# A change to a kernel

A Trainium2 kernel in Tile for eight cores. Each change is traced through the code before it is run; then its result is given, and at the end why.

## The inputs

From the reference program:

~~~python
kernel_name = 'mk_pixart_resid_d1_seqx_r4_dd5409'
~~~

The reference program's inputs, by name, type and shape, before any split over the cores:

~~~text
x: bfloat16 [8, 256, 256]
cond_1024: bfloat16 [8, 256]
ctx_1024: bfloat16 [8, 256, 256]
L0_xcond_q_mu: bfloat16 [1, 1, 256]
L0_xcond_q_logsig: bfloat16 [1, 1, 256]
L0_xcond_lnkv_g: bfloat16 [256]
L0_xcond_lnkv_b: bfloat16 [256]
L0_xcond_lnq_g: bfloat16 [256]
L0_xcond_lnq_b: bfloat16 [256]
L0_xcond_lnm_g: bfloat16 [256]
L0_xcond_lnm_b: bfloat16 [256]
L0_xcond_lnp_g: bfloat16 [256]
L0_xcond_lnp_b: bfloat16 [256]
L0_xcond_wk: bfloat16 [256, 256]
L0_xcond_bk: bfloat16 [256]
L0_xcond_wv: bfloat16 [256, 256]
L0_xcond_bv: bfloat16 [256]
L0_xcond_wq: bfloat16 [256, 256]
L0_xcond_bq: bfloat16 [256]
L0_xcond_wu: bfloat16 [256, 256]
L0_xcond_bu: bfloat16 [256]
L0_xcond_w1: bfloat16 [256, 256]
L0_xcond_b1: bfloat16 [256]
L0_xcond_w2: bfloat16 [256, 256]
L0_xcond_b2: bfloat16 [256]
L0_ffn_W_fc: bfloat16 [1024, 256]
L0_ffn_ln_w: bfloat16 [1024]
L0_ffn_ln_b: bfloat16 [1024]
L0_ffn_W_proj: bfloat16 [256, 1024]
~~~

## The kernel

This version passes the check below.

~~~python
import contextlib
import math
import concourse.bass as bass
import concourse.tile as tile
from concourse import mybir
from concourse.replica_groups import get_dma_mask_from_physical
from concourse.libnrt import PhysicalAddress, logical_to_physical_core_id
BF = mybir.dt.bfloat16
F32 = mybir.dt.float32
ALU = mybir.AluOpType
ACT = mybir.ActivationFunctionType
AX = mybir.AxisListType
ENG = mybir.EngineType
X = "L0_xcond_"
D = 256
H = 1024
LN_EPS = 1e-5
EXP_SET = "natural_log_exp_and_others"
VA = ["q_logsig", "q_mu", "lnkv_g", "lnkv_b", "bk"]
VB = ["bv", "bu", "lnp_b", "lnp_g", "lnm_g", "lnm_b", "b1", "b2", "cond"]
def _bf16_floor(v):
    m, e = math.frexp(v)
    return math.ldexp(math.floor(m * 256) / 256, e)
EPS_A = _bf16_floor(math.sqrt(D * LN_EPS))
EPS_B = math.sqrt(D * LN_EPS - EPS_A * EPS_A)
EPS_HI = _bf16_floor(LN_EPS)
EPS_LO = LN_EPS - EPS_HI
def input_shard_spec():
    b = ("core_a", "core_b", "hbm")
    return {"x": (b, None, None), "cond_1024": (b, None), "ctx_1024": (b, None, None)}
def kernel(tc, ins, outs):
    nc = tc.nc
    V, S, T, G = nc.vector, nc.scalar, nc.tensor, nc.gpsimd
    out = outs[0]
    with contextlib.ExitStack() as es:
        sb = es.enter_context(tc.sbuf_pool(name="sb", bufs=1))
        wk_ = es.enter_context(tc.sbuf_pool(name="work", bufs=2))
        ps = es.enter_context(tc.psum_pool(name="ps", bufs=1))
        recv = [sb.tile([128, 8, D], BF, name=f"recv{c}") for c in range(2)]
        def bank(tag, shape, dt=F32, name=None):
            return ps.tile(shape, dt, tag=tag, name=name or tag)
        def pc(ap):
            return ap.rearrange("(c p) d -> p c d", p=128)
        def load(q, name, ap, shape):
            t = sb.tile(shape, BF, name=name)
            q.dma_start(out=t[:], in_=ap)
            return t
        def w_in(name):
            return pc(ins[X + name][:, :])
        def vrow(q, t, i, n):
            if n == "cond":
                a = ins["cond_1024"][0:1, :]
            elif n.startswith("q_"):
                a = ins[X + n][0, 0:1, :]
            else:
                a = ins[X + n][:].unsqueeze(0)
            q.dma_start(out=t[i:i + 1, :], in_=a)
        vA = sb.tile([len(VA), D], BF, name="vA")
        vB = sb.tile([len(VB), D], BF, name="vB")
        ctx = load(nc.sync, "ctx", pc(ins["ctx_1024"][0]), [128, 2, D])
        x = load(nc.scalar, "x", pc(ins["x"][0]), [128, 2, D])
        wq = load(nc.sync, "wq", w_in("wq"), [128, 2, D])
        wk = load(nc.scalar, "wk", w_in("wk"), [128, 2, D])
        S.preload_act_table_set(EXP_SET)
        vrow(nc.gpsimd, vA, 2, "lnkv_g")
        lnqg = sb.tile([128, 2], BF, name="lnqg")
        nc.sync.dma_start(out=lnqg[:], in_=ins[X + "lnq_g"][:].rearrange("(c p) -> p c", p=128))
        vrow(nc.gpsimd, vA, 3, "lnkv_b")
        vrow(nc.gpsimd, vA, 4, "bk")
        vrow(nc.sync, vA, 0, "q_logsig")
        vrow(nc.sync, vA, 1, "q_mu")
        ident = sb.tile([128, 128], BF, name="ident")
        G.memset(ident[:], 0.0)
        G.affine_select(out=ident[:], in_=ident[:], compare_op=ALU.not_equal, fill=1.0,
                        base=0, pattern=[[-1, 128]], channel_multiplier=1)
        P = sb.tile([128, 2, D], BF, name="P")
        G.memset(P[:], -1.0 / D)
        for c in range(2):
            G.affine_select(out=P[:, c, :], in_=P[:, c, :], compare_op=ALU.not_equal, fill=1.0 - 1.0 / D,
                            base=c * 128, pattern=[[-1, D]], channel_multiplier=1)
        wv = load(nc.sync, "wv", w_in("wv"), [128, 2, D])
        wu = load(nc.sync, "wu", w_in("wu"), [128, 2, D])
        for i, n in enumerate(VB):
            vrow(nc.gpsimd, vB, i, n)
        w1 = load(nc.sync, "w1", w_in("w1"), [128, 2, D])
        w2 = load(nc.sync, "w2", w_in("w2"), [128, 2, D])
        lnv = sb.tile([16, 128], BF, name="lnv")
        nc.gpsimd.dma_start(out=lnv[0:8, :], in_=ins["L0_ffn_ln_w"][:].rearrange("(a b) -> a b", b=128))
        nc.gpsimd.dma_start(out=lnv[8:16, :], in_=ins["L0_ffn_ln_b"][:].rearrange("(a b) -> a b", b=128))
        wfc = load(nc.sync, "wfc", pc(ins["L0_ffn_W_fc"][:, :]), [128, 8, D])
        wpj = load(nc.sync, "wpj", pc(ins["L0_ffn_W_proj"][:, :]), [128, 2, H])
        def const(name, shape, val, dt=BF, eng=G):
            t = sb.tile(shape, dt, name=name)
            eng.memset(t[:], val)
            return t
        man = es.enter_context(contextlib.ExitStack())
        man.enter_context(tc.manual_schedule(engines={ENG.Activation, ENG.PE, ENG.DVE}))
        wz = const("wz", [128, 512], 0.0, BF, V)
        for r in recv:
            V.memset(r[:], 0.0)
        cc = es.enter_context(tc.collective(
            replica_groups=[list(range(8))], shared_outs=[recv[0][:], recv[1][:]], sems=2))
        warm = bank("b2", [128, 512], F32, "warm")
        for _ in range(8):
            T.matmul(warm[:], wz[:, 0:128], wz[:], start=True, stop=True)
        eps_ln = const("eps_ln", [128, 1], LN_EPS, F32, V)
        eps_d = const("eps_d", [128, 1], D * LN_EPS, F32, V)
        phalf = const("phalf", [128, 2], 0.5, F32)
        nhalf = const("nhalf", [128, 2], -0.5, F32)
        onesf = const("onesf", [128, 128], 1.0, F32)
        ones = const("ones", [128, 128], 1.0)
        ones1 = ones[0:1, :]
        eh = const("eh", [128, 1], 1.0 / H)
        ep2 = sb.tile([1, 2], BF, name="ep2")
        G.memset(ep2[:, 0:1], EPS_HI)
        G.memset(ep2[:, 1:2], EPS_LO)
        identf = sb.tile([128, 128], F32, name="identf")
        G.tensor_copy(identf[:], ident[:])
        def power(dst, src, e):
            G.tensor_tensor(out=dst, in0=src, in1=e[:, 0:dst.shape[-1]], op=ALU.pow)
        def stats2(srcs, name):
            st = sb.tile([128, 2, 6], F32, name=f"st_{name}")
            mv = sb.tile([128, 2, 2], F32, name=f"mv_{name}")
            for c in range(2):
                V.bn_stats(out=st[:, c, :], in_=srcs[c])
            for c in range(2):
                V.bn_aggr(out=mv[:, c, :], in_=st[:, c, :])
            return mv
        def rstd2(mv, name, bias, scale=1.0):
            r = sb.tile([128, 2], F32, name=f"r_{name}")
            S.activation(out=r[:], in_=mv[:, :, 1], func=ACT.Ln, bias=bias[:], scale=scale)
            S.activation(out=r[:], in_=r[:], func=ACT.Exp, scale=-0.5)
            return r
        mvc = stats2([ctx[:, 0, :], ctx[:, 1, :]], "ctx")
        rctx = rstd2(mvc, "ctx", eps_ln)
        mvx = stats2([x[:, 0, :], x[:, 1, :]], "x")
        rx = rstd2(mvx, "x", eps_ln)
        xhT_p = bank("b0", [128, 2, D], BF, "xhT_p")
        for c in range(2):
            xh = wk_.tile([128, D], BF, name="xh", tag="xh")
            V.tensor_scalar(out=xh[:], in0=ctx[:, c, :], scalar1=mvc[:, c, 0:1], scalar2=rctx[:, c:c + 1],
                            op0=ALU.subtract, op1=ALU.mult)
            for d in range(2):
                T.transpose(xhT_p[:, d, c * 128:(c + 1) * 128], xh[:, d * 128:(d + 1) * 128], ident[:])
        def transpose_w(w, tag, name):
            p = bank(tag, [128, 2, D], BF, name + "_p")
            for a in range(2):
                for b in range(2):
                    T.transpose(p[:, b, a * 128:(a + 1) * 128], w[:, a, b * 128:(b + 1) * 128], ident[:])
            t = sb.tile([128, 2, D], BF, name=name)
            V.tensor_copy(t[:], p[:])
            return t
        wqg = sb.tile([128, 2, D], BF, name="wqg")
        for c in range(2):
            V.tensor_scalar(out=wqg[:, c, :], in0=wq[:, c, :], scalar1=lnqg[:, c:c + 1], scalar2=256.0,
                            op0=ALU.mult, op1=ALU.mult)
        wqT_p = bank("b2", [128, 2, D], F32, "wqT_p")
        for k in range(2):
            for c in range(2):
                T.matmul(wqT_p[:, k, :], wqg[:, c, k * 128:(k + 1) * 128], P[:, c, :], start=c == 0, stop=c == 1)
        wqT = sb.tile([128, 2, D], BF, name="wqT")
        S.copy(out=wqT[:], in_=wqT_p[:])
        wkT = transpose_w(wk, "b1", "wkT")
        def columns(t, names, tag):
            p = bank(tag, [128, 2, 16], BF, t.name + "col_p")
            n = len(names)
            for d in range(2):
                T.transpose(p[:, d, 0:n], t[:, d * 128:(d + 1) * 128], ident[0:n, 0:n])
            cb = sb.tile([128, 2, n], BF, name=t.name + "colb")
            V.tensor_copy(cb[:], p[:, :, 0:n])
            cf = sb.tile([128, 2, n], F32, name=t.name + "colf")
            V.tensor_copy(cf[:], cb[:])
            return cb, cf
        colA, colAf = columns(vA, VA, "b4")
        colB = colBf = None
        def CB(n, d):
            t, i = (colA, VA.index(n)) if n in VA else (colB, VB.index(n))
            return t[:, d, i:i + 1]
        def C(n, d):
            t, i = (colAf, VA.index(n)) if n in VA else (colBf, VB.index(n))
            return t[:, d, i:i + 1]
        def rowb(psum, n, start, stop):
            t, names = (vA, VA) if n in VA else (vB, VB)
            i = names.index(n)
            T.matmul(psum, ident[0:len(names), i:i + 1].to_broadcast([len(names), 128]), t[:, :], start=start, stop=stop)
        rows_p = bank("b5", [128, 2, D], F32, "rows_p")
        rowb(rows_p[:, 0, :], "q_logsig", True, True)
        rowb(rows_p[:, 1, :], "q_mu", True, True)
        eB = sb.tile([128, D], BF, name="eB")
        S.activation(out=eB[:], in_=rows_p[:, 0, :], func=ACT.Exp)
        s0 = []
        for c in range(2):
            xn = wk_.tile([128, D], BF, name="xn", tag="xn")
            V.tensor_scalar(out=xn[:], in0=x[:, c, :], scalar1=mvx[:, c, 0:1], scalar2=rx[:, c:c + 1],
                            op0=ALU.subtract, op1=ALU.mult)
            V.tensor_tensor(out=xn[:], in0=xn[:], in1=eB[:], op=ALU.mult)
            s = sb.tile([128, D], BF, name=f"s0{c}")
            V.tensor_tensor(out=s[:], in0=xn[:], in1=rows_p[:, 1, :], op=ALU.add)
            s0.append(s)
        def bias_col(w, vec, tag, name):
            p = bank(tag, [128, 2], F32, name + "_p")
            for k in range(2):
                for c in range(2):
                    T.matmul(p[:, k:k + 1], w[:, c, k * 128:(k + 1) * 128], CB("lnkv_b", c), start=c == 0, stop=c == 1)
            t = sb.tile([128, 2], BF, name=name)
            for k in range(2):
                V.tensor_scalar(out=t[:, k:k + 1], in0=p[:, k:k + 1], scalar1=C(vec, k), scalar2=None, op0=ALU.add)
            return t
        bkc = bias_col(wk, "bk", "b4", "bkc")
        xhT = sb.tile([128, 2, D], BF, name="xhT")
        V.tensor_copy(xhT[:], xhT_p[:])
        M_p = bank("b3", [128, 2, D], F32, "M_p")
        for c in range(2):
            for k in range(2):
                T.matmul(M_p[:, c, :], wkT[:, k, c * 128:(c + 1) * 128], wqT[:, k, :], start=k == 0, stop=k == 1)
        M = sb.tile([128, 2, D], BF, name="M")
        S.activation(out=M[:, 0, :], in_=M_p[:, 0, :], func=ACT.Identity, scale=C("lnkv_g", 0))
        V.tensor_scalar(out=M[:, 1, :], in0=M_p[:, 1, :], scalar1=C("lnkv_g", 1), scalar2=None, op0=ALU.mult)
        bA_p = bank("b4", [128, 2], F32, "bA_p")
        for d in range(2):
            for k in range(2):
                T.matmul(bA_p[:, d:d + 1], wqT[:, k, d * 128:(d + 1) * 128], bkc[:, k:k + 1], start=k == 0, stop=k == 1)
        bA = sb.tile([128, 2], F32, name="bA")
        V.tensor_copy(bA[:], bA_p[:])
        mvs = stats2([s0[0][:], s0[1][:]], "s0")
        rs0 = rstd2(mvs, "s0", eps_d, float(D))
        s0T_p = bank("b6", [128, 2, D], BF, "s0T_p")
        s0T = sb.tile([128, 2, D], BF, name="s0T")
        for c in range(2):
            sn = wk_.tile([128, D], BF, name="sn", tag="sn")
            V.tensor_scalar(out=sn[:], in0=s0[c][:], scalar1=mvs[:, c, 0:1], scalar2=rs0[:, c:c + 1],
                            op0=ALU.subtract, op1=ALU.mult)
            for d in range(2):
                T.transpose(s0T_p[:, d, c * 128:(c + 1) * 128], sn[:, d * 128:(d + 1) * 128], ident[:])
        V.tensor_copy(s0T[:], s0T_p[:])
        A_p = bank("b0", [128, 2, D], F32, "A_p")
        for d in range(2):
            for c in range(2):
                T.matmul(A_p[:, d, :], M[:, c, d * 128:(d + 1) * 128], xhT[:, c, :], start=c == 0, stop=c == 1)
        A = sb.tile([128, 2, D], BF, name="A")
        S.activation(out=A[:, 0, :], in_=A_p[:, 0, :], func=ACT.Identity, bias=bA[:, 0:1])
        V.tensor_scalar(out=A[:, 1, :], in0=A_p[:, 1, :], scalar1=bA[:, 1:2], scalar2=None, op0=ALU.add)
        L_p = bank("b7", [128, 2, D], F32, "L_p")
        for n in range(2):
            for d in range(2):
                T.matmul(L_p[:, n, :], A[:, d, n * 128:(n + 1) * 128], s0T[:, d, :], start=d == 0, stop=d == 1)
        wvT = transpose_w(wv, "b1", "wvT")
        colB, colBf = columns(vB, VB, "b4")
        G_p = bank("b2", [128, 2, D], F32, "G_p")
        for d in range(2):
            for k in range(2):
                T.matmul(G_p[:, d, :], wu[:, k, d * 128:(d + 1) * 128], wvT[:, k, :], start=k == 0, stop=k == 1)
        Gt = sb.tile([128, 2, D], BF, name="Gt")
        S.copy(out=Gt[:], in_=G_p[:])
        bvc = bias_col(wv, "bv", "b4", "bvc")
        bvu_p = bank("b4", [128, 2], F32, "bvu_p")
        for d in range(2):
            for k in range(2):
                T.matmul(bvu_p[:, d:d + 1], wu[:, k, d * 128:(d + 1) * 128], bvc[:, k:k + 1], start=k == 0, stop=k == 1)
        bvu = sb.tile([128, 2], BF, name="bvu")
        for d in range(2):
            V.tensor_scalar(out=bvu[:, d:d + 1], in0=bvu_p[:, d:d + 1], scalar1=C("bu", d), scalar2=C("lnp_b", d),
                            op0=ALU.add, op1=ALU.add)
        Wvu_p = bank("b3", [128, 2, D], F32, "Wvu_p")
        for c in range(2):
            for d in range(2):
                T.matmul(Wvu_p[:, c, :], Gt[:, d, c * 128:(c + 1) * 128], P[:, d, :], start=d == 0, stop=d == 1)
        Wvu = sb.tile([128, 2, D], BF, name="Wvu")
        S.activation(out=Wvu[:, 0, :], in_=Wvu_p[:, 0, :], func=ACT.Identity, scale=C("lnkv_g", 0))
        V.tensor_scalar(out=Wvu[:, 1, :], in0=Wvu_p[:, 1, :], scalar1=C("lnkv_g", 1), scalar2=None, op0=ALU.mult)
        VU_p = bank("b1", [128, 2, D], F32, "VU_p")
        for n in range(2):
            for d in range(2):
                T.matmul(VU_p[:, n, :], bvu[:, d:d + 1].to_broadcast([128, 128]), P[:, d, :], start=d == 0, stop=False)
            for c in range(2):
                T.matmul(VU_p[:, n, :], xhT[:, c, n * 128:(n + 1) * 128], Wvu[:, c, :], start=False, stop=c == 1)
        VU1 = sb.tile([128, 2, D + 1], BF, name="VU1")
        G.memset(VU1[:, :, D:D + 1], 1.0)
        S.copy(out=VU1[:, 0, 0:D], in_=VU_p[:, 0, :])
        V.tensor_copy(VU1[:, 1, 0:D], VU_p[:, 1, :])
        bpcB_p = bank("b5", [128, D], F32, "bpcB_p")
        for d in range(2):
            T.matmul(bpcB_p[:], CB("lnp_b", d).to_broadcast([128, 128]), P[:, d, :], start=d == 0, stop=d == 1)
        bpcB = sb.tile([128, D], F32, name="bpcB")
        S.copy(out=bpcB[:], in_=bpcB_p[:])
        prev = []
        for c in range(2):
            pv = wk_.tile([128, D], F32, name=f"prev{c}", tag=f"prev{c}")
            V.scalar_tensor_tensor(out=pv[:], in0=s0[c][:], scalar=mvs[:, c, 0:1], in1=bpcB[:],
                                   op0=ALU.subtract, op1=ALU.subtract)
            prev.append(pv)
        W1s = sb.tile([128, 2, D], BF, name="W1s")
        for c in range(2):
            V.tensor_scalar(out=W1s[:, c, :], in0=w1[:, c, :], scalar1=C("lnm_g", c), scalar2=16.0,
                            op0=ALU.mult, op1=ALU.mult)
        b1B_p = bank("b4", [128, D], F32, "b1B_p")
        for d in range(2):
            T.matmul(b1B_p[:], CB("lnm_b", d).to_broadcast([128, 128]), w1[:, d, :], start=d == 0, stop=False)
        rowb(b1B_p[:], "b1", False, True)
        b1B = sb.tile([128, D], F32, name="b1B")
        S.copy(out=b1B[:], in_=b1B_p[:])
        Ap = sb.tile([128, 2, D], BF, name="Ap")
        Pgs = sb.tile([128, 2, D], BF, name="Pgs")
        for d in range(2):
            V.tensor_scalar(out=Ap[:, d, :], in0=A[:, d, :], scalar1=C("lnp_g", d), scalar2=None, op0=ALU.mult)
            V.tensor_scalar(out=Pgs[:, d, :], in0=P[:, d, :], scalar1=C("lnp_g", d), scalar2=16.0,
                            op0=ALU.mult, op1=ALU.mult)
        w2T = transpose_w(w2, "b5", "w2T")
        cc_p = bank("b4", [128, 2], F32, "cc_p")
        for d in range(2):
            for c in range(2):
                T.matmul(cc_p[:, d:d + 1], P[:, c, d * 128:(d + 1) * 128], CB("lnp_b", c), start=c == 0, stop=c == 1)
        bpc = sb.tile([128, 2], F32, name="bpc")
        V.tensor_copy(bpc[:], cc_p[:])
        gl = sb.tile([128, 2, 2], BF, name="gl")
        bp2 = sb.tile([128, 2], BF, name="bp2")
        for d in range(2):
            V.tensor_scalar(out=gl[:, d, 0:1], in0=C("lnp_g", d), scalar1=bpc[:, d:d + 1], scalar2=32.0 / D,
                            op0=ALU.mult, op1=ALU.mult)
            V.tensor_scalar(out=gl[:, d, 1:2], in0=C("lnp_g", d), scalar1=16.0 / D, scalar2=None, op0=ALU.mult)
            V.tensor_scalar(out=bp2[:, d:d + 1], in0=bpc[:, d:d + 1], scalar1=bpc[:, d:d + 1], scalar2=1.0 / D,
                            op0=ALU.mult, op1=ALU.mult)
        v2_p = bank("b4", [128, 2], F32, "v2_p")
        for d in range(2):
            T.matmul(v2_p[:, 0:1], ones[:], bp2[:, d:d + 1], start=d == 0, stop=d == 1)
        for d in range(2):
            T.matmul(v2_p[:, 1:2], ones[:], CB("lnp_b", d), start=d == 0, stop=d == 1)
        v2e = sb.tile([128, 1], F32, name="v2e")
        V.tensor_scalar(out=v2e[:], in0=v2_p[:, 0:1], scalar1=LN_EPS, scalar2=None, op0=ALU.add)
        mxb = sb.tile([128, 2], F32, name="mxb")
        for c in range(2):
            V.tensor_scalar(out=mxb[:, c:c + 1], in0=v2_p[:, 1:2], scalar1=1.0 / D, scalar2=mvx[:, c, 0:1],
                            op0=ALU.mult, op1=ALU.add)
        glP_p = bank("b4", [128, 2, 2], F32, "glP_p")
        for d in range(2):
            for c in range(2):
                T.matmul(glP_p[:, d, :], P[:, c, d * 128:(d + 1) * 128], gl[:, c, :], start=c == 0, stop=c == 1)
        glP = sb.tile([128, 2, 2], BF, name="glP")
        V.tensor_copy(glP[:], glP_p[:])
        PPg_p = bank("b6", [128, 2, D], F32, "PPg_p")
        for d in range(2):
            for c in range(2):
                T.matmul(PPg_p[:, d, :], P[:, c, d * 128:(d + 1) * 128], Pgs[:, c, :], start=c == 0, stop=c == 1)
        PPg = sb.tile([128, 2, D], BF, name="PPg")
        S.copy(out=PPg[:], in_=PPg_p[:])
        PAp_p = bank("b3", [128, 2, D], F32, "PAp_p")
        for d in range(2):
            for c in range(2):
                T.matmul(PAp_p[:, d, :], P[:, c, d * 128:(d + 1) * 128], Ap[:, c, :], start=c == 0, stop=c == 1)
        PAp = sb.tile([128, 2, D], BF, name="PAp")
        S.copy(out=PAp[:], in_=PAp_p[:])
        def w2_times(rhs, dst, tag, name):
            p = bank(tag, [128, 2, D], F32, name + "_p")
            for j in range(2):
                for d in range(2):
                    T.matmul(p[:, j, :], w2T[:, d, j * 128:(j + 1) * 128], rhs[:, d, :], start=d == 0, stop=d == 1)
            S.copy(out=dst, in_=p[:])
        NY = D + 4
        w2y = sb.tile([128, 2, NY], BF, name="w2y")
        G.memset(w2y[:, :, D:D + 2], 0.0)
        w2_times(P, w2y[:, :, 0:D], "b5", "w2c")
        w2l_p = bank("b4", [128, 2, 2], F32, "w2l_p")
        for j in range(2):
            for d in range(2):
                T.matmul(w2l_p[:, j, :], w2T[:, d, j * 128:(j + 1) * 128], glP[:, d, :], start=d == 0, stop=d == 1)
        V.tensor_copy(w2y[:, :, D + 2:NY], w2l_p[:])
        w2g = sb.tile([128, 2, D], BF, name="w2g")
        w2_times(PPg, w2g[:], "b6", "w2g")
        W2A = sb.tile([128, 2, D], BF, name="W2A")
        w2_times(PAp, W2A[:], "b3", "W2A")
        br_p = bank("b4", [1, NY], F32, "br_p")
        for i, n in enumerate(("b2", "cond")):
            for d in range(2):
                T.matmul(br_p[:, 0:D], CB(n, d), P[:, d, :], start=i == 0 and d == 0, stop=i == 1 and d == 1)
        for i, n in enumerate(("b2", "cond")):
            for d in range(2):
                T.matmul(br_p[:, D + 2:NY], CB(n, d), glP[:, d, :], start=i == 0 and d == 0, stop=i == 1 and d == 1)
        ybr = sb.tile([1, NY], BF, name="ybr")
        V.memset(ybr[:, D:D + 1], EPS_A)
        V.memset(ybr[:, D + 1:D + 2], EPS_B)
        V.tensor_copy(ybr[:, 0:D], br_p[:, 0:D])
        V.tensor_copy(ybr[:, D + 2:NY], br_p[:, D + 2:NY])
        gr_p = bank("b5", [1, 2, D], F32, "gr_p")
        for c in range(2):
            for i, n in enumerate(("b2", "cond")):
                for d in range(2):
                    T.matmul(gr_p[:, c, :], CB(n, d), PPg[:, d, :], start=i == 0 and d == 0, stop=i == 1 and d == 1)
        ygr = sb.tile([1, 2, D], BF, name="ygr")
        V.tensor_copy(ygr[:], gr_p[:])
        bl_p = bank("b4", [128, 2], F32, "bl_p")
        for n_ in range(2):
            for i, n in enumerate(("b2", "cond")):
                for d in range(2):
                    T.matmul(bl_p[:, n_:n_ + 1], PAp[:, d, n_ * 128:(n_ + 1) * 128], CB(n, d),
                             start=i == 0 and d == 0, stop=i == 1 and d == 1)
        bl = sb.tile([128, 2], F32, name="bl")
        V.tensor_copy(bl[:], bl_p[:])
        cB_p = bank("b6", [128, D], F32, "cB_p")
        for d in range(2):
            T.matmul(cB_p[:], CB("lnp_b", d).to_broadcast([128, 128]), A[:, d, :], start=d == 0, stop=d == 1)
        cBh = sb.tile([128, D], BF, name="cBh")
        S.mul(out=cBh[:], in_=cB_p[:], mul=1.0 / 16)
        cBl = sb.tile([128, D], BF, name="cBl")
        V.scalar_tensor_tensor(out=cBl[:], in0=cB_p[:], scalar=1.0 / 16, in1=cBh[:], op0=ALU.mult, op1=ALU.subtract)
        xbc = sb.tile([128, 2, D], F32, name="xbc")
        for c in range(2):
            V.scalar_tensor_tensor(out=xbc[:, c, :], in0=x[:, c, :], scalar=mvx[:, c, 0:1], in1=bpcB[:],
                                   op0=ALU.subtract, op1=ALU.add)
        NW = float(D * H)
        nident = sb.tile([128, 128], BF, name="nident")
        V.tensor_scalar(out=nident[:], in0=ident[:], scalar1=-1.0, scalar2=None, op0=ALU.mult)
        tn_cols = sb.tile([128, 2], BF, name="tn_cols")
        G.memset(tn_cols[:, 0:1], 2.0)
        G.memset(tn_cols[:, 1:2], -1.0)
        lncolb = sb.tile([128, 16], BF, name="lncolb")
        WfT = sb.tile([128, 2, H], BF, name="WfT")
        WpT = sb.tile([128, 8, D], BF, name="WpT")
        WpS = sb.tile([128, 8, D + 2], BF, name="WpS")
        G.memset(WpS[:, :, D:D + 1], -1.0 / H)
        G.memset(WpS[:, :, D + 1:D + 2], 1.0 / H)
        c12 = sb.tile([128, 2, D], F32, name="c12")
        xb2 = sb.tile([128, 2, D], F32, name="xb2")
        queues = {"D": [], "P": [], "A": []}
        done = set()
        def step(eng, key, deps, fn):
            queues[eng].append((key, deps, fn))
        def fill(D_=0, P_=0, A_=0):
            for q, k in (("D", D_), ("P", P_), ("A", A_)):
                while k and queues[q] and all(d in done for d in queues[q][0][1]):
                    key, _, fn = queues[q].pop(0)
                    fn()
                    done.add(key)
                    k -= 1
        def ternary_steps(w, nm):
            flat = w[:].rearrange("p a b -> p (a b)")
            ab = sb.tile([128, 4, 512], BF, name=nm + "_ab")
            pos = sb.tile([128, 4, 512], BF, name=nm + "_pos")
            neg = sb.tile([128, 4, 512], BF, name=nm + "_neg")
            th = sb.tile([128, 3], F32, name=nm + "_t")
            st = {}
            def relu(i):
                V.tensor_scalar(out=ab[:, i, :], in0=flat[:, i * 512:(i + 1) * 512], scalar1=0.0, scalar2=None, op0=ALU.max)
            def sums(i):
                if i == 0:
                    st["p"] = bank("b2", [128, 2], F32, nm + "_s")
                for k in range(4):
                    T.matmul(st["p"][:, 0:1], ab[:, i, k * 128:(k + 1) * 128], tn_cols[:, 0:1],
                             start=i == 0 and k == 0, stop=False)
                    T.matmul(st["p"][:, 0:1], flat[:, i * 512 + k * 128:i * 512 + (k + 1) * 128], tn_cols[:, 1:2],
                             start=False, stop=i == 3 and k == 3)
            def col():
                V.tensor_copy(th[:, 2:3], st["p"][:, 0:1])
            def tot():
                T.matmul(st["p"][:, 1:2], onesf[:], th[:, 2:3], start=True, stop=True)
            def thr():
                V.tensor_scalar(out=th[:, 0:1], in0=st["p"][:, 1:2], scalar1=0.5 / NW, scalar2=0.5e-6, op0=ALU.mult, op1=ALU.add)
                V.tensor_scalar(out=th[:, 1:2], in0=st["p"][:, 1:2], scalar1=-0.5 / NW, scalar2=-0.5e-6, op0=ALU.mult, op1=ALU.add)
            def cmp(i, s):
                dst, op = (pos, ALU.is_gt) if s == 0 else (neg, ALU.is_lt)
                V.tensor_scalar(out=dst[:, i, :], in0=flat[:, i * 512:(i + 1) * 512], scalar1=th[:, s:s + 1], scalar2=None, op0=op)
            for i in range(4):
                step("D", f"{nm}r{i}", [], lambda i=i: relu(i))
                step("P", f"{nm}s{i}", [f"{nm}r{i}"], lambda i=i: sums(i))
            step("D", f"{nm}col", [f"{nm}s3"], col)
            step("P", f"{nm}tot", [f"{nm}col"], tot)
            step("D", f"{nm}thr", [f"{nm}tot"], thr)
            for i in range(4):
                for s_ in range(2):
                    step("D", f"{nm}c{i}{s_}", [f"{nm}thr"], lambda i=i, s_=s_: cmp(i, s_))
            return pos[:].rearrange("p a b -> p (a b)"), neg[:].rearrange("p a b -> p (a b)")
        fpos, fneg = ternary_steps(wfc, "fc")
        ppos, pneg = ternary_steps(wpj, "pj")
        tp = {}
        def tern_T(p, sl, pos, neg):
            T.matmul(p, pos[:, sl], ident[:], start=True, stop=False)
            T.matmul(p, neg[:, sl], nident[:], start=False, stop=True)
        def wf_T(half, d):
            p = tp["f", half, d] = bank("b2", [128, 512], F32, "WfT_p")
            for i in range(4):
                hc = half * 4 + i
                tern_T(p[:, i * 128:(i + 1) * 128], slice(hc * D + d * 128, hc * D + d * 128 + 128), fpos, fneg)
        def wp_T(pr):
            p = tp["p", pr] = bank("b2", [128, 2, D], F32, "WpT_p")
            for i in range(2):
                for d in range(2):
                    hc = pr * 2 + i
                    tern_T(p[:, i, d * 128:(d + 1) * 128], slice(d * H + hc * 128, d * H + hc * 128 + 128), ppos, pneg)
        def ln_T():
            tp["ln"] = bank("b2", [128, 16], BF, "lncol_p")
            T.transpose(tp["ln"][:], lnv[:], ident[0:16, 0:16])
        def wp_S(hc):
            V.tensor_scalar(out=WpS[:, hc, 0:D], in0=WpT[:, hc, :], scalar1=lncolb[:, hc:hc + 1], scalar2=None, op0=ALU.mult)
        def c12_mm(i):
            if i == 0:
                tp["c"] = bank("b2", [128, 2, D], F32, "c12_p")
            for hc in range(8):
                lhs = ones[:] if i == 0 else lncolb[:, 8 + hc:9 + hc].to_broadcast([128, 128])
                T.matmul(tp["c"][:, i, :], lhs, WpS[:, hc, 0:D] if i == 0 else WpT[:, hc, :], start=hc == 0, stop=hc == 7)
        def c12_out():
            S.copy(out=c12[:], in_=tp["c"][:])
            for c in range(2):
                G.tensor_tensor(out=xb2[:, c, :], in0=xbc[:, c, :], in1=c12[:, 1, :], op=ALU.add)
        for half in range(2):
            for d in range(2):
                step("P", f"wfT{half}{d}", [f"fcc{half * 2 + 1}1"] + ([] if half == d == 0 else [f"wfA{(half * 2 + d - 1)}"]),
                     lambda half=half, d=d: wf_T(half, d))
                step("A", f"wfA{half * 2 + d}", [f"wfT{half}{d}"],
                     lambda half=half, d=d: S.copy(out=WfT[:, d, half * 512:(half + 1) * 512], in_=tp["f", half, d][:]))
        step("P", "lnT", ["wfA3"], ln_T)
        step("D", "lnc", ["lnT"], lambda: V.tensor_copy(lncolb[:], tp["ln"][:]))
        for pr in range(4):
            step("P", f"wpT{pr}", [f"pjc{2 + pr // 2}1"] + (["lnc"] if pr == 0 else [f"wpA{pr - 1}"]), lambda pr=pr: wp_T(pr))
            step("A", f"wpA{pr}", [f"wpT{pr}"],
                 lambda pr=pr: S.copy(out=WpT[:, pr * 2:pr * 2 + 2, :], in_=tp["p", pr][:]))
            for i in range(2):
                step("D", f"wpS{pr * 2 + i}", [f"wpA{pr}", "lnc"], lambda hc=pr * 2 + i: wp_S(hc))
        step("P", "c12a", ["wpS7"], lambda: c12_mm(0))
        step("P", "c12b", ["c12a"], lambda: c12_mm(1))
        step("A", "c12o", ["c12b"], c12_out)
        def eps_tile(name):
            t = sb.tile([128, D + 2], BF, name=name)
            G.memset(t[:, D:D + 1], EPS_A)
            G.memset(t[:, D + 1:D + 2], EPS_B)
            return t
        s1 = [eps_tile(f"s1{c}") for c in range(2)]
        x1c = [eps_tile(f"x1c{c}") for c in range(2)]
        xm, xnT = [], []
        Rb = rawS = None
        HS = [slice(0, 128), slice(128, 256)]
        for t in range(3):
            last = t == 2
            e = wk_.tile([128, 2, D], BF, name="e", tag="e")
            attn = wk_.tile([128, 2, D], BF, name="attn", tag="attn")
            sml = wk_.tile([128, 8], F32, name="sml", tag="sml")
            Ls = None if t == 0 else wk_.tile([128, 2, D], F32, name="Ls", tag="Ls")
            for n in range(2):
                nm = sml[:, n:n + 1]
                if t == 0:
                    V.tensor_reduce(out=nm, in_=L_p[:, n, :], axis=AX.X, op=ALU.max, negate=True)
                else:
                    V.tensor_tensor_reduce(out=Ls[:, n, :], in0=rawS[n][:], in1=Rb[:], scale=1.0, scalar=-3.0e38,
                                           op0=ALU.mult, op1=ALU.max, accum_out=sml[:, 6 + n:7 + n])
                    V.tensor_scalar(out=nm, in0=sml[:, 6 + n:7 + n], scalar1=-1.0, scalar2=None, op0=ALU.mult)
            fill(D_=2, P_=4)
            for n in range(2):
                src = L_p[:, n, :] if t == 0 else Ls[:, n, :]
                S.activation(out=e[:, n, :], in_=src, func=ACT.Exp, bias=sml[:, n:n + 1], accum_out=sml[:, 2 + n:3 + n])
            S.preload_act_table(ACT.Gelu)
            for n in range(2):
                V.reciprocal(out=sml[:, 4 + n:5 + n], in_=sml[:, 2 + n:3 + n])
                V.tensor_scalar(out=attn[:, n, :], in0=e[:, n, :], scalar1=sml[:, 4 + n:5 + n], scalar2=1e-8,
                                op0=ALU.mult, op1=ALU.add)
            yg = bank("b6", [128, 2, D], F32, "yg")
            T.matmul(yg[:].rearrange("p a b -> p (a b)"), ones1, ygr[:].rearrange("p a b -> p (a b)"),
                     start=True, stop=False, skip_group_check=True)
            U = [bank(f"b{c}", [128, D + 1], F32, f"U{c}") for c in range(2)]
            for n in range(2):
                for c in range(2):
                    T.matmul(U[c][:], attn[:, n, HS[c]], VU1[:, n, :], start=n == 0, stop=n == 1)
            fill(D_=2, A_=1)
            ssq = wk_.tile([128, 2], F32, name="ssq", tag="ssq")
            rc = wk_.tile([128, 4], F32, name="rc", tag="rc")
            for c in range(2):
                V.reciprocal(out=rc[:, c:c + 1], in_=U[c][:, D:D + 1])
                V.scalar_tensor_tensor(out=s1[c][:, 0:D], in0=U[c][:, 0:D], scalar=rc[:, c:c + 1], in1=prev[c][:],
                                       op0=ALU.mult, op1=ALU.add)
                junk = wk_.tile([128, D + 2], BF, name="junk", tag="junk")
                S.activation(out=junk[:], in_=s1[c][:], func=ACT.Square, accum_out=ssq[:, c:c + 1])
                power(rc[:, 2 + c:3 + c], ssq[:, c:c + 1], nhalf)
            s1T = wk_.tile([128, 2, D], BF, name="s1T", tag="s1T")
            h, y = [], []
            for c in range(2):
                p = bank(f"b{c}", [128, 2, 128], BF, f"s1T_p{c}")
                for d in range(2):
                    T.transpose(p[:, d, :], s1[c][:, HS[d]], ident[:])
                V.tensor_copy(s1T[:, :, HS[c]], p[:])
            for c in range(2):
                hh = bank(f"b{4 + c}", [128, D], F32, f"h{c}")
                for d in range(2):
                    T.matmul(hh[:], s1T[:, d, HS[c]], W1s[:, d, :], start=d == 0, stop=d == 1)
                h.append(hh)
            raw = []
            if not last:
                for n in range(2):
                    p = bank(("b7", "b3")[n], [128, D], F32, f"raw{n}")
                    for d in range(2):
                        T.matmul(p[:], Ap[:, d, HS[n]], s1T[:, d, :], start=d == 0, stop=False, skip_group_check=True)
                    raw.append(p)
            fill(A_=1)
            gT = wk_.tile([128, 2, D], BF, name="gT", tag="gT")
            hTs = []
            for c in range(2):
                hs = wk_.tile([128, D], BF, name=f"hs{c}", tag=f"hs{c}")
                V.scalar_tensor_tensor(out=hs[:], in0=h[c][:], scalar=rc[:, 2 + c:3 + c], in1=b1B[:],
                                       op0=ALU.mult, op1=ALU.add)
                hT = bank(f"b{c}", [128, 2, 128], BF, f"hT{c}")
                for j in range(2):
                    T.transpose(hT[:, j, :], hs[:, HS[j]], ident[:])
                yy = bank(f"b{4 + c}", [128, NY], F32, f"y{c}")
                T.matmul(yy[:], ones1, ybr[:], start=True, stop=False, skip_group_check=True)
                T.matmul(yy[:, 0:D], ident[:], s1[c][:, 0:D], start=False, stop=False, skip_group_check=True)
                for d in range(2):
                    T.matmul(yy[:, D + 2:NY], s1T[:, d, HS[c]], gl[:, d, :], start=False, stop=False, skip_group_check=True)
                y.append(yy)
                S.activation(out=gT[:, :, HS[c]], in_=hT[:], func=ACT.Gelu)
            fill(D_=4)
            for c in range(2):
                for d in range(2):
                    T.matmul(yg[:, c, :], s1T[:, d, HS[c]], Pgs[:, d, :], start=False, stop=False, skip_group_check=True)
            tn = wk_.tile([128, 16], F32, name="tn", tag="tn")
            q0, sv, rinv, tq, Qv, rq = (tn[:, 2 * i:2 * i + 2] for i in range(6))
            for c in range(2):
                for k in range(2):
                    T.matmul(y[c][:], gT[:, k, HS[c]], w2y[:, k, :], start=False, stop=k == 1, skip_group_check=True)
                junk = wk_.tile([128, D + 2], BF, name="junk", tag="junk")
                S.activation(out=junk[:], in_=y[c][:, 0:D + 2], func=ACT.Square, accum_out=q0[:, c:c + 1])
                if last:
                    power(rinv[:, c:c + 1], q0[:, c:c + 1], nhalf)
            for c in range(2):
                for k in range(2):
                    T.matmul(yg[:, c, :], gT[:, k, HS[c]], w2g[:, k, :], start=False, stop=k == 1, skip_group_check=True)
            if not last:
                S.preload_act_table_set(EXP_SET)
                power(sv, q0, phalf)
                st6 = wk_.tile([128, 2, 6], F32, name="st6", tag="st6")
                mv2 = wk_.tile([128, 2, 2], F32, name="mv2", tag="mv2")
                for c in range(2):
                    V.bn_stats(out=st6[:, c, :], in_=yg[:, c, :])
                for c in range(2):
                    V.bn_aggr(out=mv2[:, c, :], in_=st6[:, c, :])
                for n in range(2):
                    for k in range(2):
                        T.matmul(raw[n][:], W2A[:, k, HS[n]], gT[:, k, :], start=False, stop=False, skip_group_check=True)
                V.scalar_tensor_tensor(out=tq, in0=q0, scalar=v2e[:], in1=mv2[:, :, 1], op0=ALU.mult, op1=ALU.add)
                for c in range(2):
                    V.tensor_scalar(out=Qv[:, c:c + 1], in0=sv[:, c:c + 1], scalar1=y[c][:, D + 2:D + 3],
                                    scalar2=tq[:, c:c + 1], op0=ALU.mult, op1=ALU.add)
                power(rq, Qv, nhalf)
                power(rinv, q0, nhalf)
                dS = wk_.tile([128, D], BF, name="dS", tag="dS")
                for c in range(2):
                    V.tensor_scalar(out=dS[:, HS[c]], in0=ident[:], scalar1=sv[:, c:c + 1], scalar2=None, op0=ALU.mult)
                for n in range(2):
                    for c in range(2):
                        for i, cb in enumerate((cBh, cBl)):
                            T.matmul(raw[n][:, HS[c]], cb[:, HS[n]], dS[:, HS[c]], start=False, stop=i == 1, skip_group_check=True)
                rawS = [wk_.tile([128, D], F32, name=f"rawS{n}", tag=f"rawS{n}") for n in range(2)]
                V.tensor_scalar(out=rawS[0][:], in0=raw[0][:], scalar1=bl[:, 0:1], scalar2=None, op0=ALU.add)
                S.activation(out=rawS[1][:], in_=raw[1][:], func=ACT.Identity, bias=bl[:, 1:2])
                dR = wk_.tile([128, 2, 128], F32, name="dR", tag="dR")
                Rb = bank("b0", [128, D], F32, "Rb")
                for c in range(2):
                    V.tensor_scalar(out=dR[:, c, :], in0=identf[:], scalar1=rq[:, c:c + 1], scalar2=None, op0=ALU.mult)
                for c in range(2):
                    T.matmul(Rb[:, HS[c]], onesf[:], dR[:, c, :], start=True, stop=True)
                prev = []
                for c in range(2):
                    pv = wk_.tile([128, D], F32, name=f"prev{c}", tag=f"prev{c}")
                    S.activation(out=pv[:], in_=yg[:, c, :], func=ACT.Copy, scale=rinv[:, c:c + 1])
                    prev.append(pv)
                fill(A_=1)
            else:
                fill(D_=3, P_=2, A_=1)
                for c in range(2):
                    V.scalar_tensor_tensor(out=x1c[c][:, 0:D], in0=yg[:, c, :], scalar=rinv[:, c:c + 1], in1=xbc[:, c, :],
                                           op0=ALU.mult, op1=ALU.add)
                    junk = wk_.tile([128, D + 2], BF, name="junk", tag="junk")
                    S.activation(out=junk[:], in_=x1c[c][:], func=ACT.Square, accum_out=sv[:, c:c + 1])
                    power(rq[:, c:c + 1], sv[:, c:c + 1], nhalf)
                for c in range(2):
                    V.scalar_tensor_tensor(out=tq[:, c:c + 1], in0=y[c][:, D + 3:NY], scalar=rinv[:, c:c + 1],
                                           in1=mxb[:, c:c + 1], op0=ALU.mult, op1=ALU.add)
                    xx = sb.tile([128, D], F32, name=f"xm{c}")
                    S.activation(out=xx[:], in_=yg[:, c, :], func=ACT.Identity, scale=rinv[:, c:c + 1], bias=tq[:, c:c + 1])
                    xm.append(xx)
                fill(D_=2, P_=2, A_=2)
                for c in range(2):
                    dF = wk_.tile([128, 128], BF, name="dF", tag="dF")
                    V.tensor_scalar(out=dF[:], in0=ident[:], scalar1=rq[:, c:c + 1], scalar2=None, op0=ALU.mult)
                    p = bank(f"b{c}", [128, 2, 128], F32, f"xnT_p{c}")
                    for d in range(2):
                        T.matmul(p[:, d, :], x1c[c][:, HS[d]], dF[:], start=True, stop=True)
                    xt = sb.tile([128, 2, 128], BF, name=f"xnT{c}")
                    V.tensor_copy(xt[:], p[:])
                    xnT.append(xt)
                for _ in range(60):
                    fill(D_=1, P_=1, A_=1)
        assert not any(queues.values()), {k: [s[0] for s in v] for k, v in queues.items()}
        fin = []
        ftag = [["b2", "b3"], ["b7", "b0"]]
        g = [sb.tile([128, 8, 128], BF, name=f"fg{c}") for c in range(2)]
        gq = [sb.tile([128, 8, 128], BF, name=f"fgq{c}") for c in range(2)]
        for c in range(2):
            for half in range(2):
                p = bank(ftag[c][half], [128, 4, 128], F32, f"f{c}{half}")
                for i in range(4):
                    hc = half * 4 + i
                    for d in range(2):
                        T.matmul(p[:, i, :], WfT[:, d, hc * 128:(hc + 1) * 128], xnT[c][:, d, :], start=d == 0, stop=d == 1)
                sl = slice(half * 4, half * 4 + 4)
                S.activation(out=g[c][:, sl, :], in_=p[:], func=ACT.Gelu, scale=16.0)
                V.tensor_tensor(out=gq[c][:, sl, :], in0=g[c][:, sl, :], in1=g[c][:, sl, :], op=ALU.mult)
        for c in range(2):
            xr = wk_.tile([128, D], F32, name=f"xr{c}", tag=f"xr{c}")
            G.tensor_tensor(out=xr[:], in0=xm[c][:], in1=xb2[:, c, :], op=ALU.add)
            o = bank(f"b{4 + c}", [128, D + 3], F32, f"o{c}")
            for hc in range(8):
                T.matmul(o[:, 0:D + 2], g[c][:, hc, :], WpS[:, hc, :], start=hc == 0, stop=hc == 7, skip_group_check=True)
            for i in range(2):
                T.matmul(o[:, D + 2:D + 3], ones1, ep2[:, i:i + 1], start=False, stop=False, skip_group_check=True)
            for hc in range(8):
                T.matmul(o[:, D + 2:D + 3], gq[c][:, hc, :], eh[:], start=False, stop=hc == 7, skip_group_check=True)
            fv = wk_.tile([128, 2], F32, name=f"fv{c}", tag=f"fv{c}")
            V.tensor_scalar(out=fv[:, 0:1], in0=o[:, D:D + 1], scalar1=o[:, D + 1:D + 2], scalar2=o[:, D + 2:D + 3],
                            op0=ALU.mult, op1=ALU.add)
            power(fv[:, 1:2], fv[:, 0:1], nhalf)
            t1 = wk_.tile([128, D], F32, name=f"t1{c}", tag=f"t1{c}")
            V.scalar_tensor_tensor(out=t1[:], in0=c12[:, 0, :], scalar=o[:, D:D + 1], in1=o[:, 0:D], op0=ALU.mult, op1=ALU.add)
            rt = sb.tile([128, D], BF, name=f"res{c}")
            V.scalar_tensor_tensor(out=rt[:], in0=t1[:], scalar=fv[:, 1:2], in1=xr[:], op0=ALU.mult, op1=ALU.add)
            fin.append(rt)
            nc.sync.dma_start(out=out[0, c * 128:(c + 1) * 128, :], in_=rt[:])
        man.close()
        for arm in tc.SwitchCoreId([ENG.Pool]):
            rank = arm.logical % 8
            dst_pa = _pa_of(arm, 0)
            if rank == 0:
                cc.wait_entry_barrier(synchronizes=[recv[0][:], recv[1][:]])
                n_eng = sum(bin(m).count("1") for m in _masks(arm))
                for c in range(2):
                    cc.wait_inc(cc.sems[c], n_eng, acquire=[recv[c][:]])
            else:
                mask = get_dma_mask_from_physical(arm.pa.phys, dst_pa.phys)
                for c in range(2):
                    cc.remote_dma(recv[c][:, rank, :], fin[c][:], remote_sem=cc.sems[c],
                                  pid=dst_pa.pnc, routing_id=dst_pa.rid, dma_engine_mask=mask)
        for c in range(2):
            for q, (a, b) in zip((nc.sync, nc.scalar), ((1, 4), (4, 8))):
                q.dma_start(out=out[a:b, c * 128:(c + 1) * 128, :].rearrange("r p d -> p r d"), in_=recv[c][:, a:b, :])
def _pa_of(arm, rank):
    phys = logical_to_physical_core_id(arm.logical - arm.logical % 8 + rank, arm.pa.node_id)
    return PhysicalAddress.from_phys(phys, node_id=arm.pa.node_id)
def _masks(arm):
    return [get_dma_mask_from_physical(_pa_of(arm, r).phys, arm.pa.phys) for r in range(1, 8)]
~~~

## The check

Each version is built for the chip and then run in the instruction-level simulator with its race detector on. The run must end, and the outputs must be finite and agree with the reference within bounds. A version can fail by a data race, a semaphore race, a deadlock, NaN or inf, wrong values, a read of memory that it has not written, or a refusal by the build. The simulator fills memory that was never written with NaN and refuses most reads of bytes that still belong to an earlier tile. Tile gives a tile its slot at its first write; tiles of one tag take their slots in the order in which the code first writes them, while other ready work may be reordered; a deadlock over slots is found when the kernel is built. The race detector takes semaphore waits and drains, with what follows from them, as order. Queue order serves between TensorE's matmuls and transposes, except in the row-tile case below; on another engine it does not order a compute instruction's write after an earlier compute instruction's read, whatever the distance. It also counts as data races, when nothing orders them, two engines on one PSUM bank and 32-partition quadrant, reads included; two matmuls from different row tiles of one tiling mode into one bank and quadrant; and two Pool instructions in which different Q7 cores both read or both write the same 16 partitions, the cores being counted from each operand's start partition. A wait on an engine's compute instruction covers its earlier compute instructions. Most reads of SBUF or PSUM bytes last written under another tensor's name are refused, padding included.

## Change 1, to the kernel above

~~~diff
--- before.py
+++ after.py
@@ -93,16 +93,16 @@
             t = sb.tile(shape, dt, name=name)
             eng.memset(t[:], val)
             return t
-        man = es.enter_context(contextlib.ExitStack())
-        man.enter_context(tc.manual_schedule(engines={ENG.Activation, ENG.PE, ENG.DVE}))
         wz = const("wz", [128, 512], 0.0, BF, V)
         for r in recv:
             V.memset(r[:], 0.0)
         cc = es.enter_context(tc.collective(
             replica_groups=[list(range(8))], shared_outs=[recv[0][:], recv[1][:]], sems=2))
-        warm = bank("b2", [128, 512], F32, "warm")
-        for _ in range(8):
-            T.matmul(warm[:], wz[:, 0:128], wz[:], start=True, stop=True)
+        def keep_warm(k, tag="b2"):
+            w = bank(tag, [128, 512], F32, "warm")
+            for _ in range(k):
+                T.matmul(w[:], wz[:, 0:128], wz[:], start=True, stop=True)
+        keep_warm(8)
         eps_ln = const("eps_ln", [128, 1], LN_EPS, F32, V)
         eps_d = const("eps_d", [128, 1], D * LN_EPS, F32, V)
         phalf = const("phalf", [128, 2], 0.5, F32)
@@ -522,6 +522,8 @@
             G.memset(t[:, D:D + 1], EPS_A)
             G.memset(t[:, D + 1:D + 2], EPS_B)
             return t
+        man = es.enter_context(contextlib.ExitStack())
+        man.enter_context(tc.manual_schedule(engines={ENG.Activation, ENG.PE, ENG.DVE}))
         s1 = [eps_tile(f"s1{c}") for c in range(2)]
         x1c = [eps_tile(f"x1c{c}") for c in range(2)]
         xm, xnT = [], []
@@ -550,6 +552,7 @@
                 V.reciprocal(out=sml[:, 4 + n:5 + n], in_=sml[:, 2 + n:3 + n])
                 V.tensor_scalar(out=attn[:, n, :], in0=e[:, n, :], scalar1=sml[:, 4 + n:5 + n], scalar2=1e-8,
                                 op0=ALU.mult, op1=ALU.add)
+            keep_warm(6)
             yg = bank("b6", [128, 2, D], F32, "yg")
             T.matmul(yg[:].rearrange("p a b -> p (a b)"), ones1, ygr[:].rearrange("p a b -> p (a b)"),
                      start=True, stop=False, skip_group_check=True)
~~~

### Trace

1. Diff order:
   - Hunk 1 removes the early `tc.manual_schedule(engines={ENG.Activation, ENG.PE, ENG.DVE})` and turns the eight warm matmuls into `keep_warm(k, tag="b2")`, called as `keep_warm(8)`. It touches PSUM tag `b2`, shape [128, 512] F32, and reads `wz`.
   - Hunk 2 re-enters the manual schedule just before `s1`, so the prologue on ACT, PE and DVE is now ordered by Tile.
   - Hunk 3 adds `keep_warm(6)` in each of the three trips, after `attn` and before `yg`. It touches `b2` again, one new tile per trip.

2. Hunk 1, the warm tile. `w[:]` is 512 fp32, which is 2 KiB, one bank. `wz` is BF [128, 512], written by `const("wz", ..., V)` before any use. Operands: lhsT [128, 128] and rhs [128, 512], both SBUF, output in PSUM. The Trainium skill's PSUM page limits one matmul output to one bank; 512 columns fit exactly. Nothing reads `w`. Legal as an instruction.

3. Hunk 2, the prologue under automatic order. Could reordering change a value or lock a slot? Each prologue tile carries tracked reads and writes, so the waits follow from data. `b2` order there is `warm`, `wqT_p`, `G_p`. `wqT_p` is read by `S.copy(out=wqT[:], in_=wqT_p[:])` before `G_p` is first written in code, and `G_p` is read by `S.copy(out=Gt[:], in_=G_p[:])`. `b4` runs through `vAcol_p`, `bkc_p`, `bA_p`, `vBcol_p` and later tiles, each fully read before the next is written in code. `L_p` on `b7` stays open until trip 0, and the next `b7` tile, `raw0`, comes after its reads. No prologue tile is used after its successor's first write, so the code order itself is a solution for the slots.

4. Hunk 2, the moved context. `man.close()` still stands after the final section, and the `with` stack still holds it. `eps_tile` is defined above and writes through G, which the manual set does not include. This closes without a finding.

5. Hunk 3: who else holds `b2` in the loop? `sums` has `if i == 0: st["p"] = bank("b2", [128, 2], F32, nm + "_s")`, and later `col`, `tot` and `thr` use the same `st["p"]`. `ps` has `bufs=1`, so `b2` has one slot. Is `fc_s` open when `keep_warm(6)` runs?

6. Trip 0 by hand. Queue D begins fcr0, fcr1, fcr2, fcr3, fccol, fcthr. Queue P begins fcs0, fcs1, fcs2, fcs3, fctot, pjs0. `fill(D_=2, P_=4)` takes D first: fcr0 and fcr1. Then P: fcs0 needs fcr0, done, and allocates and writes `fc_s` on `b2`; fcs1 needs fcr1, done. fcs2 needs fcr2, not done, so P stops. Four of the sixteen chunk pairs per sum call give 8 matmuls each; after two calls the sum is half made.

7. Next in trip 0 comes `keep_warm(6)`: a new `b2` tile `warm`, first written on PE. It needs `fc_s` to give up the slot. A release depends on all accessors of the tile.

8. Remaining accessors of `fc_s`: `fill(D_=2, A_=1)` does fcr2 and fcr3; `fill(D_=4)` finds fccol blocked because fcs3 is not in `done`. Trip 1's first `fill(D_=2, P_=4)` issues fcs2 and fcs3, then fctot is blocked. So fcs2, fcs3, fccol, fctot and fcthr are all written in code after trip 0's warm matmuls.

9. Could PE do fcs2 ahead of `warm`? From hunk 2 on, `man.enter_context(tc.manual_schedule(...ENG.PE...))` is in force before the loop, so PE keeps code order: warm matmul, then fcs2. The warm matmul waits for the release of `fc_s`; that release waits for fcs2; fcs2 stands behind the warm matmul on PE. The circle is closed, on every schedule.

10. Does the unchanged code avoid this itself? Its `b2` users in the loop are chained through `done`: pjs0 follows fctot in P, `wfT` waits on compares, and `wfA`, `lnc` and `wpA` gate the next bank. fcthr, the last reader of `fc_s`, reads through DVE and does not need pjs0. `keep_warm` stands outside that chain.

11. Weighing: instruction legality and prologue order close. The `b2` slot cycle is certain and met while the build assigns slots, before any simulated value exists. The forecast is a deadlock found at the build, in trip 0, between `warm` and `fc_s`.

Verdict before the run: it deadlocks (chance of passing: 3 in 100).

### Result

The version deadlocked.

~~~text
concourse.bass_interp.DeadlockException: Deadlock detected!
Tile warm_594 (needed by I-595, InstMatmult from kernel.py::104) is waiting for a slot of tag 'b2' of pool 'ps' (bufs=1); all of that tag's slots are held by fc_s_570.
If the tiles on a line above must be live at the same time, raise bufs= for their tag or give some of them another tag.
Core 0, ins I-596, InstMatmult from kernel.py::104 deadlocked waiting for instruction I-595, InstMatmult from kernel.py::104 to start in instruction I-596
Core 0, ins I-597, InstMatmult from kernel.py::104 deadlocked waiting for instruction I-596, InstMatmult from kernel.py::104 to start in instruction I-597
Core 0, ins I-602, InstMatmult from kernel.py::557 deadlocked waiting for instruction I-600, InstMatmult from kernel.py::104 to start in instruction I-602
Core 0, ins I-605, InstMatmult from kernel.py::562 deadlocked waiting for instruction I-602, InstMatmult from kernel.py::557 to start in instruction I-605
Core 0, ins I-606, InstMatmult from kernel.py::562 deadlocked waiting for instruction I-605, InstMatmult from kernel.py::562 to start in instruction I-606
Core 0, ins I-607, InstMatmult from kernel.py::562 deadlocked waiting for instruction I-605, InstMatmult from kernel.py::562 to start in instruction I-607
Core 0, ins I-607, InstMatmult from kernel.py::562 deadlocked waiting for instruction I-606, InstMatmult from kernels/tile_own_d
~~~

## Trying a fix

Steps 7 to 9 already found this: `warm_594`, needed by I-595 (line 104), waits for `fc_s_570`, whose remaining sums follow on PE. The filler needs a bank whose holder is finished. Tag `b6` supplies it, since `yg` takes that slot next anyway.

~~~diff
--- before.py
+++ after.py
@@ -553,5 +553,5 @@
                 V.tensor_scalar(out=attn[:, n, :], in0=e[:, n, :], scalar1=sml[:, 4 + n:5 + n], scalar2=1e-8,
                                 op0=ALU.mult, op1=ALU.add)
-            keep_warm(6)
+            keep_warm(6, "b6")
             yg = bank("b6", [128, 2, D], F32, "yg")
             T.matmul(yg[:].rearrange("p a b -> p (a b)"), ones1, ygr[:].rearrange("p a b -> p (a b)"),
~~~

In trip 0 `b6` last held `cB_p`, read for `cBh` and `cBl`; later it holds the previous `yg`, read by `bn_stats` and the `prev` copies. All those reads precede the filler, and `yg` opens its own group with `start=True`. Eight banks remain. The fills on `b2` return to their guarded chain. The remaining risk is a fault in the automatically ordered prologue that the build's deadlock hid, which seems small. Chance of passing: 87 in 100.

The patched version passed the check.

The pass confirms that the slot cycle on `b2` was the fault and that the automatically ordered prologue hid no second one that the check finds; the patched version was not run on a chip. The patch cures the fault and keeps all three hunks. The filler gives up running beside the `prev` copies of the trip before, which read `b6`. By the code, tag `b1` would serve as well.

## Why change 1 failed

The deciding rules are Tile's release of a slot only after all accessors of its tile, and the code order that `tc.manual_schedule` keeps on PE in the loop. Uses of the older tile that stand behind a PE write to a new tile of the tag then cannot go before it, and that write waits for them.

In the passing kernel before this change, no `b2` tile opened between fcs0 and fcthr. The later tiles of the tag came from the step queues as well, except `f00`, which opens once the queues are empty.

On a chip. The build stops while the instructions are being ordered, so no program exists and nothing reaches a chip.

The trace in hindsight. Steps 6 to 9 decided it, and they hold.

Step 10 is false in "chained through `done`" for `wfT`: the first `wfT` depends only on "fcc11", which says nothing of `pj_s`, whose last reader is pjthr. What puts pjthr first is the count in `fill(D_=1, P_=1, A_=1)`: pjcol and pjtot go in one call, pjthr and then the first `wfT` in the next.

The result settles the doubt of step 5. The prologue and slot reasoning of step 3 is consistent with the pass of the patched version, and no second fault showed.

To carry over. When a filler tile is added on a PSUM tag with one slot under manual PE order, list the tiles of that tag that deferred steps keep open at that point in the issue order. Count the `fill` calls to see which accesses of each such tile are still to come. One that must run after the filler, by its engine's order or by a wait, closes the circle; one that need not does no such harm.
